# Start-up rework: operand load order, first query projection, construction of the block-diagonal token values, and per-batch token load

A Trainium2 kernel in Tile, reviewed for correctness before it was run.

## The reference

~~~python
import numpy as np
import jax
import jax.numpy as jnp
def _softmax(x, axis=-1):
    return jax.nn.softmax(x, axis=axis)
def _gelu(x):
    return jax.nn.gelu(x, approximate=True)
def _silu(x):
    return jax.nn.silu(x)
def _sigmoid(x):
    return jax.nn.sigmoid(x)
def _layernorm(x, axis=-1, eps=1e-05):
    m = jnp.mean(x, axis=axis, keepdims=True)
    v = jnp.var(x, axis=axis, keepdims=True)
    return (x - m) / jnp.sqrt(v + eps)
def _scatter_add(tgt, idx, src, axis=0):
    return tgt.at[idx].add(src)
def _segment_sum(src, seg, n):
    return jax.ops.segment_sum(src, seg, n)
kernel_name = 'mk_xattn_seq_d1_seqx_r2_59d396'
def setup_inputs(seed: int=0):
    np.random.seed(seed)
    _w = jnp.asarray
    def _rec_inputs():
        import jax
        import jax.numpy as jnp
        _rk = jax.random.key(seed)
        x = -0.0001548 + 1 * jax.random.normal(jax.random.fold_in(_rk, 1), (16, 100, 640), jnp.float32)
        _lenS = 100 - jax.random.randint(jax.random.fold_in(_rk, 7), (16,), 0, max(1, 100 // 4) + 1, jnp.int32)
        _lenS2 = 722 - jax.random.randint(jax.random.fold_in(_rk, 8), (16,), 0, max(1, 722 // 4) + 1, jnp.int32)
        _ctx_768P = jax.random.normal(jax.random.fold_in(_rk, 11), (16, 16, 384), jnp.float32)
        _ctx_768c = jax.random.dirichlet(jax.random.fold_in(_rk, 511), 0.3 * jnp.ones((16,), jnp.float32), (16, 722))
        _ctx_768t = jnp.einsum('bsk,bkd->bsd', _ctx_768c, _ctx_768P)
        _ctx_768t = _ctx_768t * jax.lax.rsqrt(jnp.mean(jnp.square(_ctx_768t)) + 1e-12) * 0.953939
        ctx_768 = 0.00141353 + 0.998943 * (_ctx_768t + 0.3 * jax.random.normal(jax.random.fold_in(_rk, 611), (16, 722, 384), jnp.float32))
        return (x, ctx_768)
    x, ctx_768 = _rec_inputs()
    def _L0_xattn_setup():
        import jax, jax.numpy as jnp
        import numpy as np
        HEADS = 8
        NUM_TOKENS = 4
        CROSS_ATTENTION_DIM = 384
        def _mha(q, k, v, heads=HEADS):
            B, Sq, H = q.shape
            Sk = k.shape[1]
            d = H // heads
            qh = q.reshape(B, Sq, heads, d).transpose(0, 2, 1, 3)
            kh = k.reshape(B, Sk, heads, d).transpose(0, 2, 1, 3)
            vh = v.reshape(B, Sk, heads, d).transpose(0, 2, 1, 3)
            scores = jnp.einsum('bhqd,bhkd->bhqk', qh, kh) * jnp.asarray(d, q.dtype) ** (-0.5)
            probs = jax.nn.softmax(scores, axis=-1)
            out = jnp.einsum('bhqk,bhkd->bhqd', probs, vh)
            return out.transpose(0, 2, 1, 3).reshape(B, Sq, H)
        key = jax.random.key(seed)
        ks = jax.random.split(key, 10)
        B, S, H, CAD, T = (4, 512, 640, CROSS_ATTENTION_DIM, NUM_TOKENS)
        sc = 0.02
        return {'hidden_states': jax.random.normal(ks[0], (B, S, H), jnp.float32), 'encoder_hidden_states': jax.random.normal(ks[1], (B, 77 + T, CAD), jnp.float32), 'Wq': jax.random.normal(ks[2], (H, H), jnp.float32) * sc, 'Wk': jax.random.normal(ks[3], (CAD, H), jnp.float32) * sc, 'Wv': jax.random.normal(ks[4], (CAD, H), jnp.float32) * sc, 'Wq_ca': jax.random.normal(ks[5], (T, H), jnp.float32) * sc, 'Wk_ca': jax.random.normal(ks[6], (CAD, H), jnp.float32) * sc, 'Wv_ca': jax.random.normal(ks[7], (CAD, H), jnp.float32) * sc, 'Wout': jax.random.normal(ks[8], (H, H), jnp.float32) * sc, 'b_out': jnp.zeros((H,), jnp.float32)}
    _L0_xattn_all = _L0_xattn_setup()
    _L0_xattn_in = {k: v for k, v in _L0_xattn_all.items() if k in ('Wq', 'Wk', 'Wv', 'Wq_ca', 'Wk_ca', 'Wv_ca', 'Wout', 'b_out')}
    del _L0_xattn_all
    return {'x': x, 'ctx_768': ctx_768, 'L0_xattn_Wq': _L0_xattn_in['Wq'], 'L0_xattn_Wk': _L0_xattn_in['Wk'], 'L0_xattn_Wv': _L0_xattn_in['Wv'], 'L0_xattn_Wq_ca': _L0_xattn_in['Wq_ca'], 'L0_xattn_Wk_ca': _L0_xattn_in['Wk_ca'], 'L0_xattn_Wv_ca': _L0_xattn_in['Wv_ca'], 'L0_xattn_Wout': _L0_xattn_in['Wout'], 'L0_xattn_b_out': _L0_xattn_in['b_out']}
def reference(x, ctx_768, L0_xattn_Wq, L0_xattn_Wk, L0_xattn_Wv, L0_xattn_Wq_ca, L0_xattn_Wk_ca, L0_xattn_Wv_ca, L0_xattn_Wout, L0_xattn_b_out):
    import jax
    import jax.numpy as jnp
    def _L0_xattn_ref(hidden_states, encoder_hidden_states, Wq, Wk, Wv, Wq_ca, Wk_ca, Wv_ca, Wout, b_out):
        import jax, jax.numpy as jnp
        import numpy as np
        HEADS = 8
        NUM_TOKENS = 4
        CROSS_ATTENTION_DIM = 384
        def _mha(q, k, v, heads=HEADS):
            B, Sq, H = q.shape
            Sk = k.shape[1]
            d = H // heads
            qh = q.reshape(B, Sq, heads, d).transpose(0, 2, 1, 3)
            kh = k.reshape(B, Sk, heads, d).transpose(0, 2, 1, 3)
            vh = v.reshape(B, Sk, heads, d).transpose(0, 2, 1, 3)
            scores = jnp.einsum('bhqd,bhkd->bhqk', qh, kh) * jnp.asarray(d, q.dtype) ** (-0.5)
            probs = jax.nn.softmax(scores, axis=-1)
            out = jnp.einsum('bhqk,bhkd->bhqd', probs, vh)
            return out.transpose(0, 2, 1, 3).reshape(B, Sq, H)
        residual = hidden_states
        unet_size = residual.shape[1]
        end_pos = encoder_hidden_states.shape[1] - NUM_TOKENS
        enc = encoder_hidden_states[:, :end_pos, :]
        ca = encoder_hidden_states[:, end_pos:, :]
        query = hidden_states @ Wq
        keyt = enc @ Wk
        valt = enc @ Wv
        hs = _mha(query, keyt, valt)
        ca_q1 = jnp.einsum('btc,th->bch', ca, Wq_ca)
        indices = np.linspace(0, CROSS_ATTENTION_DIM - 1, unet_size).astype(np.int64)
        ca_q1 = ca_q1[:, indices, :]
        ca_hs1 = _mha(ca_q1, residual, residual)
        ca_q2 = ca_hs1 @ Wq
        ca_k2 = ca @ Wk_ca
        ca_v2 = ca @ Wv_ca
        ca_hs2 = _mha(ca_q2, ca_k2, ca_v2)
        out = hs + ca_hs2
        out = out @ Wout + b_out
        out = out + residual
        return out
    x = _L0_xattn_ref(x, ctx_768, L0_xattn_Wq, L0_xattn_Wk, L0_xattn_Wv, L0_xattn_Wq_ca, L0_xattn_Wk_ca, L0_xattn_Wv_ca, L0_xattn_Wout, L0_xattn_b_out)
    return x
_drawn_inputs = setup_inputs
def setup_inputs(seed=0):
    import zlib
    import numpy as np
    out = dict(_drawn_inputs(seed))
    spreads = {'L0_xattn_b_out': (0.0, 0.1)}
    factors = {'L0_xattn_Wq': 8.0, 'L0_xattn_Wk': 8.0, 'L0_xattn_Wq_ca': 8.0, 'L0_xattn_Wk_ca': 8.0}
    for name, (base, spread) in spreads.items():
        noise = np.random.default_rng([zlib.crc32(name.encode()), seed]).standard_normal(out[name].shape)
        drawn = base * np.exp(spread * noise) if base else spread * noise
        out[name] = jnp.asarray(drawn.astype(out[name].dtype))
    for name, factor in factors.items():
        out[name] = (out[name] * factor).astype(out[name].dtype)
    return out
~~~

## The kernel before

This version passed the check below.

~~~python
from contextlib import ExitStack
import concourse.bass as bass
import concourse.tile as tile
from concourse import mybir
from concourse.masks import make_identity
from concourse._compat import with_exitstack
F32 = mybir.dt.float32
AF = mybir.ActivationFunctionType
ALU = mybir.AluOpType
AX = mybir.AxisListType
PSUM = bass.MemoryType.PSUM
B, S, H = 16, 100, 640
NH, D = 8, 80
CAD, T = 384, 4
SK = 722 - T
P = 128
HC = H // P
CC = CAD // P
KC = [(k, min(P, SK - k)) for k in range(0, SK, P)]
ROWS = NH * S
NB = ROWS // 32
OC = [(r, min(P, B * S - r)) for r in range(0, B * S, P)]
HT = NH * T
SCALE = float(D) ** -0.5
LOW = -3.0e38
HEADS = [range(c * P // D, ((c + 1) * P - 1) // D + 1) for c in range(HC)]
NHC = max(len(r) for r in HEADS)
PIECES = []
for h in range(NH):
    lo = h * D
    while lo < (h + 1) * D:
        c = lo // P
        hi = min((h + 1) * D, (c + 1) * P)
        PIECES.append((h, c, lo - h * D, lo - c * P, hi - lo))
        lo = hi
@with_exitstack
def kernel_body(
    ctx: ExitStack,
    tc: tile.TileContext,
    x: bass.AP,
    xt: bass.AP,
    enct: bass.AP,
    cat: bass.AP,
    cas: bass.AP,
    wq: bass.AP,
    wqt: bass.AP,
    wkt: bass.AP,
    wv: bass.AP,
    wqcat: bass.AP,
    wkca: bass.AP,
    wvca: bass.AP,
    wout: bass.AP,
    bout: bass.AP,
    out: bass.AP,
):
    nc = tc.nc
    const = ctx.enter_context(tc.tile_pool(name="const", bufs=1))
    inp = ctx.enter_context(tc.tile_pool(name="inp", bufs=2))
    qpool = ctx.enter_context(tc.tile_pool(name="qpool", bufs=1))
    ps2 = ctx.enter_context(tc.tile_pool(name="ps2", bufs=3, space=PSUM))
    ps1 = ctx.enter_context(tc.tile_pool(name="ps1", bufs=2, space=PSUM))
    def psum2(name):
        return ps2.tile([P, 2, 512], F32, tag="ps2", name=name)
    def psum1(name):
        return ps1.tile([P, 512], F32, tag="ps1", name=name)
    def load_x(p):
        xT = inp.tile([P, 2, HC, S], F32, tag="xT", name=f"xT_{p}")
        for j in range(2):
            nc.sync.dma_start(out=xT[:, j], in_=xt[2 * p + j])
        return xT
    def load_enc(b):
        enc = inp.tile([P, CC, SK], F32, tag="enc", name=f"enc_{b}")
        nc.sync.dma_start(out=enc, in_=enct[b])
        return enc
    wq_sb = const.tile([P, HC, H], F32, name="wq_sb")
    nc.scalar.dma_start(out=wq_sb, in_=wq.rearrange("(c p) n -> p c n", p=P))
    xT = load_x(0)
    wkt_sb = const.tile([D, NH, CAD], F32, name="wkt_sb")
    wv_sb = const.tile([P, CC, H], F32, name="wv_sb")
    wout_sb = const.tile([P, HC, H], F32, name="wout_sb")
    bias = const.tile([P, H], F32, name="bias")
    wca = const.tile([P, HC, NH, T], F32, name="wca")
    nc.gpsimd.memset(wca, 0.0)
    ident = const.tile([P, P], F32, name="ident")
    make_identity(nc, ident)
    mask = const.tile([P, NH], F32, name="mask")
    nc.vector.tensor_reduce(
        mask, ident.rearrange("p (b h t) -> p h b t", b=4, h=NH), AX.XY, ALU.add
    )
    hmask = const.tile([P, HC, NHC], F32, name="hmask")
    nc.gpsimd.memset(hmask, 1.0)
    for c in range(HC):
        first = c * P - HEADS[c][0] * D
        nc.gpsimd.affine_select(
            out=hmask[:, c], in_=hmask[:, c], compare_op=ALU.is_ge, fill=0.0,
            base=first, pattern=[[-D, NHC]], channel_multiplier=1,
        )
        nc.gpsimd.affine_select(
            out=hmask[:, c], in_=hmask[:, c], compare_op=ALU.is_ge, fill=0.0,
            base=D - 1 - first, pattern=[[D, NHC]], channel_multiplier=-1,
        )
    p2pads = []
    for j in range(4):
        p2 = const.tile([S, P], F32, name=f"p2pad_{j}")
        nc.gpsimd.memset(p2, 0.0)
        p2pads.append(p2)
    m = const.tile([P, HC, B, HT], F32, name="m")
    v2 = const.tile([P, B // 4, H], F32, name="v2")
    nc.gpsimd.memset(v2, 0.0)
    e1 = const.tile([P, ROWS], F32, name="e1")
    nc.gpsimd.memset(e1[96:, :], LOW)
    ys = []
    for j in range(2):
        y = const.tile([S, NH, HT + 1], F32, name=f"y_{j}")
        nc.gpsimd.memset(y[:, :, HT:], 1.0)
        ys.append(y)
    def project(p, xT):
        qT = qpool.tile([D, NH, 2, S], F32, tag="qT", name=f"qT_{p}")
        for n in range(HC):
            q_ps = psum1(f"q_ps_{p}_{n}")
            for c in range(HC):
                nc.tensor.matmul(
                    q_ps[:, : 2 * S].rearrange("p (j s) -> p j s", j=2),
                    wq_sb[:, c, n * P : (n + 1) * P],
                    xT[:, :, c, :],
                    start=(c == 0),
                    stop=(c == HC - 1),
                )
            qc = qpool.tile([P, 2, S], F32, tag="qc", name=f"qc_{p}_{n}", bufs=2)
            nc.vector.tensor_copy(qc.rearrange("p j s -> p (j s)"), q_ps[:, : 2 * S])
            for h, c, r, s, k in PIECES:
                if c == n:
                    nc.sync.dma_start(out=qT[r : r + k, h], in_=qc[s : s + k])
        g_ps = psum1(f"g_ps_{p}")
        for c in range(HC):
            nc.tensor.matmul(
                g_ps[:HT, : 2 * S].rearrange("p (j s) -> p j s", j=2),
                wca[:, c].rearrange("p h t -> p (h t)"),
                xT[:, :, c, :],
                start=(c == 0),
                stop=(c == HC - 1),
            )
        g = qpool.tile([HT, 2, S], F32, tag="g", name=f"g_{p}", bufs=2)
        nc.scalar.copy(g.rearrange("p j s -> p (j s)"), g_ps[:HT, : 2 * S])
        return qT, g
    def through_wk(p, qT):
        qks = [
            qpool.tile([P, CC, ROWS], F32, tag="qk", name=f"qk_{2 * p + j}", bufs=3)
            for j in range(2)
        ]
        for c in range(CC):
            for g in range(2):
                k_ps = psum2(f"qk_ps_{p}_{c}_{g}")
                for i in range(4):
                    nc.tensor.matmul(
                        k_ps[:, i // 2, (i % 2) * 2 * S : (i % 2 + 1) * 2 * S],
                        wkt_sb[:, 4 * g + i, c * P : (c + 1) * P],
                        qT[:, 4 * g + i].rearrange("d j s -> d (j s)"),
                        start=True,
                        stop=True,
                    )
                k_v = k_ps[:, :, : 4 * S].rearrange("p u (v j s) -> p u v j s", v=2, j=2)
                for j in range(2):
                    nc.scalar.copy(
                        qks[j][:, c, 4 * g * S : 4 * (g + 1) * S].rearrange(
                            "p (u v s) -> p u v s", u=2, v=2
                        ),
                        k_v[:, :, :, j, :],
                    )
        return qks
    with tc.tile_pool(name="setup", bufs=1) as setup:
        cat_sb = setup.tile([P, CC, B * T], F32, name="cat_sb")
        nc.scalar.dma_start(out=cat_sb, in_=cat.rearrange("p c b t -> p c (b t)"))
        wkca_sb = setup.tile([P, CC, H], F32, name="wkca_sb")
        nc.scalar.dma_start(out=wkca_sb, in_=wkca.rearrange("(c p) n -> p c n", p=P))
        wqt_sb = setup.tile([D, NH, H], F32, name="wqt_sb")
        nc.scalar.dma_start(out=wqt_sb, in_=wqt.rearrange("(h d) r -> d h r", d=D))
        nc.scalar.dma_start(out=wkt_sb, in_=wkt.rearrange("(h d) c -> d h c", d=D))
        for h, c, r, s, k in PIECES:
            nc.gpsimd.dma_start(
                out=wca[s : s + k, c, h, :], in_=wqcat[h * D + r : h * D + r + k, :]
            )
        enc = load_enc(0)
        wvca_sb = setup.tile([P, CC, H], F32, name="wvca_sb")
        nc.scalar.dma_start(out=wvca_sb, in_=wvca.rearrange("(c p) n -> p c n", p=P))
        nc.scalar.dma_start(out=wv_sb, in_=wv.rearrange("(c p) n -> p c n", p=P))
        nc.gpsimd.dma_start(out=bias, in_=bout[0].partition_broadcast(P))
        nc.scalar.dma_start(out=wout_sb, in_=wout.rearrange("(c p) n -> p c n", p=P))
        qT, g = project(0, xT)
        k2_ps = psum1("k2_ps")
        for h in range(NH):
            for c in range(CC):
                nc.tensor.matmul(
                    k2_ps[:D, h * B * T : (h + 1) * B * T],
                    wkca_sb[:, c, h * D : (h + 1) * D],
                    cat_sb[:, c, :],
                    start=(c == 0),
                    stop=(c == CC - 1),
                )
        k2T = setup.tile([D, NH, B * T], F32, name="k2T")
        nc.vector.tensor_copy(k2T.rearrange("d h n -> d (h n)"), k2_ps[:D, :])
        for c in range(HC):
            m_ps = psum1(f"m_ps_{c}")
            for h in range(NH):
                nc.tensor.matmul(
                    m_ps[:, h * B * T : (h + 1) * B * T],
                    wqt_sb[:, h, c * P : (c + 1) * P],
                    k2T[:, h, :],
                    start=True,
                    stop=True,
                )
            nc.vector.tensor_copy(
                m[:, c].rearrange("p b (h t) -> p h b t", h=NH),
                m_ps.rearrange("p (h b t) -> p h b t", h=NH, b=B),
            )
        qks = through_wk(0, qT)
        va_ps = psum2("va_ps")
        for c in range(CC):
            for n in range(2):
                nc.tensor.matmul(
                    va_ps[: B * T, n, : H // 2],
                    cat_sb[:, c, :],
                    wvca_sb[:, c, n * (H // 2) : (n + 1) * (H // 2)],
                    start=(c == 0),
                    stop=(c == CC - 1),
                )
        va = setup.tile([B * T, H], F32, name="va")
        nc.scalar.copy(
            va.rearrange("p (n f) -> p n f", n=2), va_ps[: B * T, :, : H // 2]
        )
        for b in range(B):
            for h in range(NH):
                r = (b % 4) * HT + h * T
                nc.sync.dma_start(
                    out=v2[r : r + T, b // 4, h * D : (h + 1) * D],
                    in_=va[b * T : (b + 1) * T, h * D : (h + 1) * D],
                )
    main = ctx.enter_context(tc.tile_pool(name="main", bufs=1))
    small = ctx.enter_context(tc.tile_pool(name="small", bufs=2))
    def token_queries(b):
        ca = small.tile([HT, S], F32, tag="ca", name=f"ca_{b}")
        for h in range(NH):
            nc.sync.dma_start(out=ca[h * T : (h + 1) * T, :], in_=cas[b])
        cad = main.tile([HT, NH, S], F32, tag="cad", name=f"cad_{b}")
        nc.gpsimd.tensor_tensor(
            cad,
            ca.unsqueeze(1).to_broadcast([HT, NH, S]),
            mask[:HT].unsqueeze(2).to_broadcast([HT, NH, S]),
            ALU.mult,
        )
        m2 = small.tile([P, HC, NHC, HT], F32, tag="m2", name=f"m2_{b}", bufs=1)
        nc.gpsimd.tensor_tensor(
            m2,
            m[:, :, b, :].unsqueeze(2).to_broadcast([P, HC, NHC, HT]),
            hmask.unsqueeze(3).to_broadcast([P, HC, NHC, HT]),
            ALU.mult,
        )
        return cad, m2
    vs = []
    for k, n in KC:
        v = main.tile([n, NH, D + 1], F32, name=f"v_{k}")
        nc.gpsimd.memset(v[:, :, D : D + 1], 1.0)
        vs.append(v)
    def wide(name):
        return main.tile([P, ROWS], F32, tag="wide", name=name, bufs=3)
    def over_partitions(top, name):
        turned = wide(f"turned_{name}").rearrange("p (b k) -> p b k", k=32)
        nc.vector.transpose(turned.rearrange("p b k -> p (b k)"), top)
        quad = small.tile([P, NB], F32, tag="quad", name=f"quad_{name}")
        nc.vector.tensor_reduce(quad, turned, AX.X, ALU.max)
        side = small.tile([32, 4, NB], F32, tag="side", name=f"side_{name}")
        for j in range(4):
            nc.vector.tensor_copy(side[:, j, :], quad[32 * j : 32 * j + 32, :])
        mx = small.tile([P, NB], F32, tag="mx", name=f"mx_{name}")
        for j in range(4):
            nc.vector.tensor_reduce(
                mx[32 * j : 32 * j + 32, :],
                side.rearrange("p q b -> p b q"),
                AX.X,
                ALU.max,
            )
        spread = wide(f"spread_{name}").rearrange("p (b k) -> p b k", k=32)
        nc.vector.tensor_copy(spread, mx.unsqueeze(2).to_broadcast([P, NB, 32]))
        over = wide(f"over_{name}")
        nc.vector.transpose(over, spread.rearrange("p b k -> p (b k)"))
        return over
    class Second:
        def __init__(self, b, xT, g, cad, m2):
            self.b, self.xT, self.g, self.cad, self.m2 = b, xT[:, b % 2], g[:, b % 2], cad, m2
        def softmax1(self):
            b = self.b
            s_ps = psum2(f"s1_ps_{b}")
            for n in range(2):
                nc.tensor.matmul(
                    s_ps[:S, n, : 4 * S],
                    self.g,
                    self.cad[:, 4 * n : 4 * n + 4, :].rearrange("p h s -> p (h s)"),
                    start=True,
                    stop=True,
                )
            nc.scalar.copy(
                e1[:S].rearrange("p (n r) -> p n r", n=2), s_ps[:S, :, : 4 * S]
            )
            over = over_partitions(e1, f"1_{b}")
            nc.vector.tensor_tensor(e1[:S], e1[:S], over[:S], ALU.subtract)
            nc.scalar.activation(e1[:S], e1[:S], AF.Exp, scale=SCALE)
        def values1(self):
            b = self.b
            y_ps = psum1(f"y_ps_{b}")
            for c in range(HC):
                lo, n = HEADS[c][0], len(HEADS[c])
                nc.tensor.matmul(
                    y_ps[:S, lo * HT : (lo + n) * HT],
                    self.xT[:, c, :],
                    self.m2[:, c, :n, :].rearrange("p h k -> p (h k)"),
                    start=(c == 0),
                    stop=(c == HC - 1),
                    skip_group_check=True,
                )
            self.y = ys[b % 2]
            nc.vector.tensor_copy(
                self.y[:, :, :HT],
                y_ps[:S, : NH * HT].rearrange("p (h k) -> p h k", h=NH),
            )
        def softmax2(self):
            b = self.b
            z_ps = psum1(f"z_ps_{b}")
            for h in range(NH):
                nc.tensor.matmul(
                    z_ps[:S, h * (HT + 1) : (h + 1) * (HT + 1)],
                    e1[:S, h * S : (h + 1) * S],
                    self.y[:, h, :],
                    start=True,
                    stop=True,
                )
            z_v = z_ps[:S, : NH * (HT + 1)].rearrange("p (h k) -> p h k", h=NH)
            rz = small.tile([S, NH], F32, tag="rz", name=f"rz_{b}")
            nc.vector.reciprocal(rz.unsqueeze(2), z_v[:, :, HT:])
            z = small.tile([S, NH, HT], F32, tag="z", name=f"z_{b}")
            nc.vector.tensor_tensor(
                z, z_v[:, :, :HT], rz.unsqueeze(2).to_broadcast([S, NH, HT]), ALU.mult
            )
            s2 = small.tile([S, NH, T], F32, tag="s2", name=f"s2_{b}")
            nc.vector.tensor_reduce(
                s2.rearrange("p h t -> p (h t)"),
                z.rearrange("p h k -> p k h"),
                AX.X,
                ALU.add,
            )
            mx = small.tile([S, NH], F32, tag="mx2", name=f"mx2_{b}")
            nc.vector.tensor_reduce(mx, s2, AX.X, ALU.max)
            e = small.tile([S, NH, T], F32, tag="e2", name=f"e2_{b}")
            nc.vector.tensor_tensor(
                e, s2, mx.unsqueeze(2).to_broadcast([S, NH, T]), ALU.subtract
            )
            nc.scalar.activation(e, e, AF.Exp, scale=SCALE)
            sm = small.tile([S, NH], F32, tag="sm2", name=f"sm2_{b}")
            nc.vector.tensor_reduce(sm, e, AX.X, ALU.add)
            nc.vector.reciprocal(sm, sm)
            j = b % 4
            nc.vector.tensor_tensor(
                p2pads[j][:, j * HT : (j + 1) * HT].rearrange("p (h t) -> p h t", t=T),
                e,
                sm.unsqueeze(2).to_broadcast([S, NH, T]),
                ALU.mult,
            )
        def transpose2(self):
            b = self.b
            t_ps = psum1(f"p2t_ps_{b}")
            nc.tensor.transpose(t_ps[:, :S], p2pads[b % 4], ident[:S, :S])
            self.p2T = small.tile([P, S], F32, tag="p2T", name=f"p2T_{b}")
            nc.vector.tensor_copy(self.p2T, t_ps[:, :S])
    hsTs = {}
    def hsT_of(r):
        if r not in hsTs:
            hsTs[r] = main.tile([P, HC, P], F32, tag="hsT", name=f"hsT_{r}", bufs=2)
        return hsTs[r]
    class Last:
        def __init__(self, b, hs, p2T):
            self.b, self.hs, self.p2T = b, hs, p2T
        def transpose(self):
            b, hs = self.b, self.hs
            c_ps = psum2(f"c_ps_{b}")
            for n in range(2):
                nc.tensor.matmul(
                    c_ps[:S, n, : H // 2],
                    self.p2T,
                    v2[:, b // 4, n * (H // 2) : (n + 1) * (H // 2)],
                    start=True,
                    stop=True,
                )
            hs_v = hs.rearrange("p (n f) -> p n f", n=2)
            nc.vector.tensor_tensor(hs_v, c_ps[:S, :, : H // 2], hs_v, ALU.add)
            t_ps = psum1(f"hst_ps_{b}")
            for c in range(HC):
                nc.tensor.transpose(
                    t_ps[:, c * S : (c + 1) * S],
                    hs[:, c * P : (c + 1) * P],
                    ident[:S, :S],
                )
            t_v = t_ps[:, : HC * S].rearrange("p (c s) -> p c s", c=HC)
            lo = b * S
            while lo < (b + 1) * S:
                r = lo // P
                hi = min((b + 1) * S, (r + 1) * P)
                nc.vector.tensor_copy(
                    hsT_of(r)[:, :, lo - r * P : hi - r * P],
                    t_v[:, :, lo - b * S : hi - b * S],
                )
                lo = hi
        def project(self):
            b = self.b
            for r, (lo, n) in enumerate(OC):
                if not b * S < lo + n <= (b + 1) * S:
                    continue
                xn = main.tile([n, H], F32, tag="xn", name=f"xn_{r}", bufs=2)
                nc.sync.dma_start(
                    out=xn, in_=x.rearrange("b s n -> (b s) n")[lo : lo + n]
                )
                nc.gpsimd.tensor_tensor(xn, xn, bias[:n], ALU.add)
                o_ps = psum2(f"o_ps_{r}")
                for c in range(HC):
                    for k in range(2):
                        nc.tensor.matmul(
                            o_ps[:n, k, : H // 2],
                            hsT_of(r)[:, c, :n],
                            wout_sb[:, c, k * (H // 2) : (k + 1) * (H // 2)],
                            start=(c == 0),
                            stop=(c == HC - 1),
                        )
                xv = xn.rearrange("p (n f) -> p n f", n=2)
                nc.vector.tensor_tensor(xv, o_ps[:n, :, : H // 2], xv, ALU.add)
                nc.gpsimd.dma_start(
                    out=out.rearrange("b s n -> (b s) n")[lo : lo + n], in_=xn
                )
    last = None
    tokens = token_queries(0)
    for b in range(B):
        p = b // 2
        second = Second(b, xT, g, *tokens)
        qk, e_in = qks[b % 2], enc
        if b % 2 == 0 and b + 2 < B:
            xT_next = load_x(p + 1)
        if b + 1 < B:
            enc = load_enc(b + 1)
            tokens = token_queries(b + 1)
        between = [
            [second.softmax1],
            [second.values1],
            [last.transpose] if last else [],
            [last.project] if last else [],
            [],
            [second.softmax2],
        ]
        st = []
        top = wide(f"top_{b}")
        for i, (k, n) in enumerate(KC):
            s_ps = psum2(f"s_ps_{b}_{i}")
            for c in range(CC):
                for n2 in range(2):
                    nc.tensor.matmul(
                        s_ps[:n, n2, : 4 * S],
                        e_in[:, c, k : k + n],
                        qk[:, c, n2 * 4 * S : (n2 + 1) * 4 * S],
                        start=(c == 0),
                        stop=(c == CC - 1),
                    )
            e = main.tile([n, ROWS], F32, tag="st", name=f"st_{b}_{i}", bufs=len(KC) + 1)
            nc.scalar.copy(
                e.rearrange("p (g r) -> p g r", g=2), s_ps[:n, :, : 4 * S]
            )
            st.append(e)
            if i == 1:
                nc.vector.tensor_tensor(top, st[0], st[1], ALU.max)
            elif i > 1:
                nc.vector.tensor_tensor(top[:n], top[:n], e, ALU.max)
            for stage in between[i]:
                stage()
        over = over_partitions(top, f"{b}")
        if b % 2 == 0 and b + 2 < B:
            qT, g_next = project(p + 1, xT_next)
        elif b + 1 < B:
            xT, g, qks = xT_next, g_next, through_wk(p + 1, qT)
        for i, (k, n) in enumerate(KC):
            v_ps = psum2(f"v_ps_{b}_{i}")
            for c in range(CC):
                for n2 in range(2):
                    nc.tensor.matmul(
                        v_ps[:n, n2, : 4 * D],
                        e_in[:, c, k : k + n],
                        wv_sb[:, c, n2 * 4 * D : (n2 + 1) * 4 * D],
                        start=(c == 0),
                        stop=(c == CC - 1),
                    )
            src = v_ps[:n, :, : 4 * D].rearrange("p g (h d) -> p g h d", d=D)
            dst = vs[i][:, :, :D].rearrange("p (g h) d -> p g h d", g=2)
            if i % 2:
                nc.vector.tensor_copy(dst, src)
            else:
                nc.scalar.copy(dst, src)
            nc.vector.tensor_tensor(st[i], st[i], over[:n], ALU.subtract)
            nc.scalar.activation(st[i], st[i], AF.Exp, scale=SCALE)
        second.transpose2()
        a_ps = psum2(f"a_ps_{b}")
        for h in range(NH):
            for i in range(len(KC)):
                nc.tensor.matmul(
                    a_ps[:S, h // 4, (h % 4) * (D + 1) : (h % 4 + 1) * (D + 1)],
                    st[i][:, h * S : (h + 1) * S],
                    vs[i][:, h, :],
                    start=(i == 0),
                    stop=(i == len(KC) - 1),
                )
        a_v = a_ps[:S, :, : 4 * (D + 1)].rearrange("p g (h e) -> p g h e", e=D + 1)
        rs = small.tile([S, 2, 4], F32, tag="rs", name=f"rs_{b}")
        nc.vector.reciprocal(rs.unsqueeze(3), a_v[:, :, :, D : D + 1])
        hs = main.tile([S, H], F32, tag="hs", name=f"hs_{b}")
        nc.vector.tensor_tensor(
            hs.rearrange("p (g h d) -> p g h d", g=2, h=4),
            a_v[:, :, :, :D],
            rs.unsqueeze(3).to_broadcast([S, 2, 4, D]),
            ALU.mult,
        )
        last = Last(b, hs, second.p2T)
    last.transpose()
    last.project()
def kernel(
    x,
    ctx_768,
    L0_xattn_Wq,
    L0_xattn_Wk,
    L0_xattn_Wv,
    L0_xattn_Wq_ca,
    L0_xattn_Wk_ca,
    L0_xattn_Wv_ca,
    L0_xattn_Wout,
    L0_xattn_b_out,
):
    import numpy as np
    import concourse.bacc as bacc
    from concourse.bass_utils import run_bass_kernel_spmd
    x, ctx = np.asarray(x), np.asarray(ctx_768)
    enc, ca = ctx[:, :SK], ctx[:, SK:]
    picked = np.linspace(0, CAD - 1, S).astype(np.int64)
    arrays = {
        "x": x,
        "xt": x.reshape(B, S, HC, P).transpose(0, 3, 2, 1),
        "enct": enc.reshape(B, SK, CC, P).transpose(0, 3, 2, 1),
        "cat": ca.reshape(B, T, CC, P).transpose(3, 2, 0, 1),
        "cas": ca[:, :, picked],
        "wq": np.asarray(L0_xattn_Wq),
        "wqt": np.asarray(L0_xattn_Wq).T,
        "wkt": np.asarray(L0_xattn_Wk).T,
        "wv": np.asarray(L0_xattn_Wv),
        "wqcat": np.asarray(L0_xattn_Wq_ca).T,
        "wkca": np.asarray(L0_xattn_Wk_ca),
        "wvca": np.asarray(L0_xattn_Wv_ca),
        "wout": np.asarray(L0_xattn_Wout),
        "bout": np.asarray(L0_xattn_b_out).reshape(1, H),
    }
    arrays = {f"in_{n}": np.ascontiguousarray(a) for n, a in arrays.items()}
    nc = bacc.Bacc("TRN2", target_bir_lowering=False, num_devices=1)
    args = [
        nc.dram_tensor(n, a.shape, mybir.dt.from_np(a.dtype), kind="ExternalInput").ap()
        for n, a in arrays.items()
    ]
    args.append(nc.dram_tensor("out_0", (B, S, H), F32, kind="ExternalOutput").ap())
    with tile.TileContext(nc) as tc:
        kernel_body(tc, *args)
    r = run_bass_kernel_spmd(nc, [arrays], core_ids=[0])
    return r.results[0]["out_0"]
~~~

## The change

The change shortens the kernel's start-up and removes many small DMAs. The first query projection runs with the contraction chunk outermost over five PSUM banks, so each chunk of Wq is used as soon as its own DMA lands, and the weight loads are issued in a new order. The block-diagonal `v2` is built by a 0/1 selection matmul on `va` followed by a head mask, in place of a memset and 128 small DMAs. Each pair of x slices, and the eight copies of the token rows, now arrive in one DMA each.

~~~diff
--- before.py
+++ after.py
@@ -64,18 +64,20 @@
     def psum1(name):
         return ps1.tile([P, 512], F32, tag="ps1", name=name)
     def load_x(p):
         xT = inp.tile([P, 2, HC, S], F32, tag="xT", name=f"xT_{p}")
-        for j in range(2):
-            nc.sync.dma_start(out=xT[:, j], in_=xt[2 * p + j])
+        nc.sync.dma_start(
+            out=xT, in_=xt[2 * p : 2 * p + 2].rearrange("b p c s -> p b c s")
+        )
         return xT
     def load_enc(b):
         enc = inp.tile([P, CC, SK], F32, tag="enc", name=f"enc_{b}")
         nc.sync.dma_start(out=enc, in_=enct[b])
         return enc
     wq_sb = const.tile([P, HC, H], F32, name="wq_sb")
-    nc.scalar.dma_start(out=wq_sb, in_=wq.rearrange("(c p) n -> p c n", p=P))
     xT = load_x(0)
+    for c in range(HC):
+        nc.scalar.dma_start(out=wq_sb[:, c], in_=wq[c * P : (c + 1) * P])
     wkt_sb = const.tile([D, NH, CAD], F32, name="wkt_sb")
     wv_sb = const.tile([P, CC, H], F32, name="wv_sb")
     wout_sb = const.tile([P, HC, H], F32, name="wout_sb")
     bias = const.tile([P, H], F32, name="bias")
@@ -105,9 +107,8 @@
         nc.gpsimd.memset(p2, 0.0)
         p2pads.append(p2)
     m = const.tile([P, HC, B, HT], F32, name="m")
     v2 = const.tile([P, B // 4, H], F32, name="v2")
-    nc.gpsimd.memset(v2, 0.0)
     e1 = const.tile([P, ROWS], F32, name="e1")
     nc.gpsimd.memset(e1[96:, :], LOW)
     ys = []
     for j in range(2):
@@ -115,23 +116,37 @@
         nc.gpsimd.memset(y[:, :, HT:], 1.0)
         ys.append(y)
     def project(p, xT):
         qT = qpool.tile([D, NH, 2, S], F32, tag="qT", name=f"qT_{p}")
-        for n in range(HC):
-            q_ps = psum1(f"q_ps_{p}_{n}")
-            for c in range(HC):
-                nc.tensor.matmul(
-                    q_ps[:, : 2 * S].rearrange("p (j s) -> p j s", j=2),
-                    wq_sb[:, c, n * P : (n + 1) * P],
-                    xT[:, :, c, :],
-                    start=(c == 0),
-                    stop=(c == HC - 1),
-                )
+        def product(q_ps, n, c):
+            nc.tensor.matmul(
+                q_ps.rearrange("p (j s) -> p j s", j=2),
+                wq_sb[:, c, n * P : (n + 1) * P],
+                xT[:, :, c, :],
+                start=(c == 0),
+                stop=(c == HC - 1),
+            )
+        def to_heads(q_ps, n):
             qc = qpool.tile([P, 2, S], F32, tag="qc", name=f"qc_{p}_{n}", bufs=2)
-            nc.vector.tensor_copy(qc.rearrange("p j s -> p (j s)"), q_ps[:, : 2 * S])
+            nc.vector.tensor_copy(qc.rearrange("p j s -> p (j s)"), q_ps)
             for h, c, r, s, k in PIECES:
                 if c == n:
                     nc.sync.dma_start(out=qT[r : r + k, h], in_=qc[s : s + k])
+        if p == 0:
+            two = [psum2(f"q_ps_{i}") for i in range(2)]
+            q_pss = [t[:, i, : 2 * S] for t in two for i in range(2)]
+            q_pss.append(psum1("q_ps_4")[:, : 2 * S])
+            for c in range(HC):
+                for n in range(HC):
+                    product(q_pss[n], n, c)
+            for n in range(HC):
+                to_heads(q_pss[n], n)
+        else:
+            for n in range(HC):
+                q_ps = psum1(f"q_ps_{p}_{n}")[:, : 2 * S]
+                for c in range(HC):
+                    product(q_ps, n, c)
+                to_heads(q_ps, n)
         g_ps = psum1(f"g_ps_{p}")
         for c in range(HC):
             nc.tensor.matmul(
                 g_ps[:HT, : 2 * S].rearrange("p (j s) -> p j s", j=2),
@@ -169,25 +184,25 @@
                     )
         return qks
     with tc.tile_pool(name="setup", bufs=1) as setup:
         cat_sb = setup.tile([P, CC, B * T], F32, name="cat_sb")
+        wkca_sb = setup.tile([P, CC, H], F32, name="wkca_sb")
+        wqt_sb = setup.tile([D, NH, H], F32, name="wqt_sb")
+        wvca_sb = setup.tile([P, CC, H], F32, name="wvca_sb")
+        nc.scalar.dma_start(out=wkt_sb, in_=wkt.rearrange("(h d) c -> d h c", d=D))
         nc.scalar.dma_start(out=cat_sb, in_=cat.rearrange("p c b t -> p c (b t)"))
-        wkca_sb = setup.tile([P, CC, H], F32, name="wkca_sb")
         nc.scalar.dma_start(out=wkca_sb, in_=wkca.rearrange("(c p) n -> p c n", p=P))
-        wqt_sb = setup.tile([D, NH, H], F32, name="wqt_sb")
-        nc.scalar.dma_start(out=wqt_sb, in_=wqt.rearrange("(h d) r -> d h r", d=D))
-        nc.scalar.dma_start(out=wkt_sb, in_=wkt.rearrange("(h d) c -> d h c", d=D))
         for h, c, r, s, k in PIECES:
             nc.gpsimd.dma_start(
                 out=wca[s : s + k, c, h, :], in_=wqcat[h * D + r : h * D + r + k, :]
             )
+        qT, g = project(0, xT)
         enc = load_enc(0)
-        wvca_sb = setup.tile([P, CC, H], F32, name="wvca_sb")
+        nc.scalar.dma_start(out=wqt_sb, in_=wqt.rearrange("(h d) r -> d h r", d=D))
+        nc.scalar.dma_start(out=wv_sb, in_=wv.rearrange("(c p) n -> p c n", p=P))
         nc.scalar.dma_start(out=wvca_sb, in_=wvca.rearrange("(c p) n -> p c n", p=P))
-        nc.scalar.dma_start(out=wv_sb, in_=wv.rearrange("(c p) n -> p c n", p=P))
         nc.gpsimd.dma_start(out=bias, in_=bout[0].partition_broadcast(P))
         nc.scalar.dma_start(out=wout_sb, in_=wout.rearrange("(c p) n -> p c n", p=P))
-        qT, g = project(0, xT)
         k2_ps = psum1("k2_ps")
         for h in range(NH):
             for c in range(CC):
                 nc.tensor.matmul(
@@ -227,21 +242,41 @@
         va = setup.tile([B * T, H], F32, name="va")
         nc.scalar.copy(
             va.rearrange("p (n f) -> p n f", n=2), va_ps[: B * T, :, : H // 2]
         )
-        for b in range(B):
-            for h in range(NH):
-                r = (b % 4) * HT + h * T
-                nc.sync.dma_start(
-                    out=v2[r : r + T, b // 4, h * D : (h + 1) * D],
-                    in_=va[b * T : (b + 1) * T, h * D : (h + 1) * D],
+        for g4 in range(B // 4):
+            rows = setup.tile([B * T, 4, NH, T], F32, name=f"rows_{g4}")
+            nc.gpsimd.tensor_copy(
+                rows,
+                ident[: B * T, g4 * 4 * T : (g4 + 1) * 4 * T]
+                .rearrange("p (b t) -> p b t", t=T)
+                .unsqueeze(2)
+                .to_broadcast([B * T, 4, NH, T]),
+            )
+            v_ps = psum2(f"v2_ps_{g4}")
+            for n in range(2):
+                nc.tensor.matmul(
+                    v_ps[:, n, : 4 * D],
+                    rows.rearrange("p b h t -> p (b h t)"),
+                    va[:, n * 4 * D : (n + 1) * 4 * D],
+                    start=True,
+                    stop=True,
+                )
+                nc.vector.tensor_tensor(
+                    v2[:, g4, n * 4 * D : (n + 1) * 4 * D].rearrange(
+                        "p (h d) -> p h d", d=D
+                    ),
+                    v_ps[:, n, : 4 * D].rearrange("p (h d) -> p h d", d=D),
+                    mask[:, 4 * n : 4 * n + 4].unsqueeze(2).to_broadcast([P, 4, D]),
+                    ALU.mult,
                 )
     main = ctx.enter_context(tc.tile_pool(name="main", bufs=1))
     small = ctx.enter_context(tc.tile_pool(name="small", bufs=2))
     def token_queries(b):
         ca = small.tile([HT, S], F32, tag="ca", name=f"ca_{b}")
-        for h in range(NH):
-            nc.sync.dma_start(out=ca[h * T : (h + 1) * T, :], in_=cas[b])
+        nc.sync.dma_start(
+            out=ca, in_=cas[b].unsqueeze(0).to_broadcast([NH, T, S])
+        )
         cad = main.tile([HT, NH, S], F32, tag="cad", name=f"cad_{b}")
         nc.gpsimd.tensor_tensor(
             cad,
             ca.unsqueeze(1).to_broadcast([HT, NH, S]),
~~~

## The check

The check is the build for the chip, then a run in the instruction-level simulator with its race detector on. The run must end, and the outputs must be finite and agree with the reference within bounds. The ways it can end:

A. it passes
B. a data race: two accesses to the same memory (SBUF, PSUM or DRAM) that nothing orders, a PSUM bank conflict among them
C. a semaphore race: a wait that different increments can meet, or an increment or clear that is not ordered with a wait and can change what the wait sees
D. deadlock or hang: instructions wait on each other for ever, whether the build finds the cycle, the simulator stops, or the run times out
E. NaN or inf turns up in an output or on the way
F. wrong values: finite, but they differ from the reference by more than the check allows
G. a read of memory that was never written or still holds another tile's data, or an access out of bounds
H. the build refuses the kernel: no space, an operand or instruction that the hardware rules do not allow, or a check of the builder such as low-precision accumulation
I. the chip stops the program with an error

## The review, before the run

**Token load (least trusted).** `nc.sync.dma_start(out=ca, in_=cas[b].unsqueeze(0).to_broadcast([NH, T, S]))` has a destination of [32, 100] and a source of [8, 4, 100] with steps 0, 100, 1. Element counts agree: 8·4·100 = 3200 = 32·100. Walking both in order puts copy h, token t on partition 4h+t, which is what the eight old DMAs wrote.

Every other DMA here has equal shapes on both sides, so a builder rule of equal shapes would refuse this one. A second danger is splitting the 32 partitions as 8×4 to match the source. The Trainium skill's DMA page says a non-leading SBUF dim that steps partitions mis-addresses. As written, the destination keeps its partitions in dim 0. The same page picks the engine count from the two sides' slowest dims separately and names a leading zero-stride broadcast, so differing dims look legal. The source repeats, but the destination names each element once.

**First projection.** Two `psum2` tiles give four banks and `psum1("q_ps_4")` a fifth. Each `q_pss[n]` uses 200 fp32 columns of its own bank. The five groups interleave, but no two share a bank, so `start=(c == 0)` clears nobody else's bits. Pools are unchanged: 3×2 + 2×1 = 8 banks. Two of three `ps2` slots and one of two `ps1` slots are held, and `g_ps_0` takes the other. The copies in `to_heads` wait only on matmuls and on two rotating `qc` slots, which the DMAs into `qT` free. There is no cycle. Names do not repeat: later pairs use `q_ps_{p}_{n}` with p ≥ 1.

**v2.** The memset is gone, so every byte must now be written. Four values of `g4` times two values of `n` write 320 columns each on all 128 partitions, covering [128, 4, 640].
- `rows[p, b, h, t]` is `ident[p, 16·g4 + 4b + t]`, so output partition 32b+4h+t receives `va` row (4·g4+b)·4+t. This is the old `r` mapping.
- `mask[p, h']` is 1 exactly when the head of p is h', for all 128 rows. `mask[:, 4 * n : 4 * n + 4]` matches the columns from 320n.
- The matmul is K=64, M=128, N=320 in one bank. Products with 1 and 0 on finite `va` keep the values; masked entries become zero.
- GpSimd reads and writes only SBUF for `rows`. VectorE takes one PSUM input (`v_ps`) and one SBUF input (`mask`).
- While VectorE reads bank 0 of `v_ps`, TensorE writes bank 1. Each read follows its matmul by dependency.

**x load.** `xt[2 * p : 2 * p + 2].rearrange("b p c s -> p b c s")` has shape [128, 2, 5, 100], equal to `xT`. The last two dims merge, which leaves three source dims with runs of 500 floats. The host array is (16, 128, 5, 100), so the layout is right.

**Wq chunks.** `wq_sb[:, c]` receives `wq[c * P : (c + 1) * P]`, the same placement as the old rearrange. All five are traced before `project(0, xT)`.

**Reordered loads.** `wkt_sb`, `cat_sb`, `wkca_sb` and the `wca` pieces precede their first use. `wqt_sb` precedes the `m_ps` matmuls, `wvca_sb` precedes `va_ps`, and `enc` precedes the main loop. The `wca` memset still comes before its DMAs and before the `g_ps` matmuls.

**Space.** `rows_0` to `rows_3` add 512 bytes per partition each to `setup`, about 43 KB in all. That pool closes before `main` opens, and `main` needs about 63 KB, so the peak does not grow.

**Races and semaphores.** There is no manual semaphore. All new accesses go through tiles, and reuse of `setup` memory by `main` is ordered as before.

**Numerics.** The order over c within each projection group is unchanged, so sums match the passing version.

Chances: A 68, B 2, C 1, D 3, E 1, F 4, G 3, H 17, I 1.

Forecast: A.

## The result

The version passed the check.

## An earlier try

An earlier version of this change was refused by the build:

~~~text
AssertionError: Memset output 0 (cad_115) accesses 96 partitions starting at partition 32; an SBUF/PSUM operand of a non-DMA instruction must start at partition 0 (up to 128 partitions), 64 (up to 64) or 32 or 96 (up to 32)
  line 605, in kernel: kernel_body(tc, *args)
  line 114, in kernel_body: nc.gpsimd.memset(cad[HT:], 0.0)
~~~

From that version to this one:

~~~diff
--- before.py
+++ after.py
@@ -81,7 +81,7 @@
     wv_sb = const.tile([P, CC, H], F32, name="wv_sb")
     wout_sb = const.tile([P, HC, H], F32, name="wout_sb")
     bias = const.tile([P, H], F32, name="bias")
-    wca = const.tile([P, HC, P], F32, name="wca")
+    wca = const.tile([P, HC, NH, T], F32, name="wca")
     nc.gpsimd.memset(wca, 0.0)
     ident = const.tile([P, P], F32, name="ident")
     make_identity(nc, ident)
@@ -110,8 +110,6 @@
     v2 = const.tile([P, B // 4, H], F32, name="v2")
     e1 = const.tile([P, ROWS], F32, name="e1")
     nc.gpsimd.memset(e1[96:, :], LOW)
-    cad = const.tile([P, NH, S], F32, name="cad")
-    nc.gpsimd.memset(cad[HT:], 0.0)
     ys = []
     for j in range(2):
         y = const.tile([S, NH, HT + 1], F32, name=f"y_{j}")
@@ -151,14 +149,14 @@
         g_ps = psum1(f"g_ps_{p}")
         for c in range(HC):
             nc.tensor.matmul(
-                g_ps[:, : 2 * S].rearrange("p (j s) -> p j s", j=2),
-                wca[:, c],
+                g_ps[:HT, : 2 * S].rearrange("p (j s) -> p j s", j=2),
+                wca[:, c].rearrange("p h t -> p (h t)"),
                 xT[:, :, c, :],
                 start=(c == 0),
                 stop=(c == HC - 1),
             )
-        g = qpool.tile([P, 2, S], F32, tag="g", name=f"g_{p}", bufs=2)
-        nc.scalar.copy(g.rearrange("p j s -> p (j s)"), g_ps[:, : 2 * S])
+        g = qpool.tile([HT, 2, S], F32, tag="g", name=f"g_{p}", bufs=2)
+        nc.scalar.copy(g.rearrange("p j s -> p (j s)"), g_ps[:HT, : 2 * S])
         return qT, g
     def through_wk(p, qT):
         qks = [
@@ -187,23 +185,23 @@
         return qks
     with tc.tile_pool(name="setup", bufs=1) as setup:
         cat_sb = setup.tile([P, CC, B * T], F32, name="cat_sb")
+        wkca_sb = setup.tile([P, CC, H], F32, name="wkca_sb")
+        wqt_sb = setup.tile([D, NH, H], F32, name="wqt_sb")
+        wvca_sb = setup.tile([P, CC, H], F32, name="wvca_sb")
+        nc.scalar.dma_start(out=wkt_sb, in_=wkt.rearrange("(h d) c -> d h c", d=D))
         nc.scalar.dma_start(out=cat_sb, in_=cat.rearrange("p c b t -> p c (b t)"))
-        wkca_sb = setup.tile([P, CC, H], F32, name="wkca_sb")
         nc.scalar.dma_start(out=wkca_sb, in_=wkca.rearrange("(c p) n -> p c n", p=P))
-        wqt_sb = setup.tile([D, NH, H], F32, name="wqt_sb")
-        nc.scalar.dma_start(out=wqt_sb, in_=wqt.rearrange("(h d) r -> d h r", d=D))
-        nc.scalar.dma_start(out=wkt_sb, in_=wkt.rearrange("(h d) c -> d h c", d=D))
         for h, c, r, s, k in PIECES:
             nc.gpsimd.dma_start(
-                out=wca[s : s + k, c, h * T : (h + 1) * T], in_=wqcat[h * D + r : h * D + r + k, :]
-            )
+                out=wca[s : s + k, c, h, :], in_=wqcat[h * D + r : h * D + r + k, :]
+            )
+        qT, g = project(0, xT)
         enc = load_enc(0)
-        wvca_sb = setup.tile([P, CC, H], F32, name="wvca_sb")
+        nc.scalar.dma_start(out=wqt_sb, in_=wqt.rearrange("(h d) r -> d h r", d=D))
+        nc.scalar.dma_start(out=wv_sb, in_=wv.rearrange("(c p) n -> p c n", p=P))
         nc.scalar.dma_start(out=wvca_sb, in_=wvca.rearrange("(c p) n -> p c n", p=P))
-        nc.scalar.dma_start(out=wv_sb, in_=wv.rearrange("(c p) n -> p c n", p=P))
         nc.gpsimd.dma_start(out=bias, in_=bout[0].partition_broadcast(P))
         nc.scalar.dma_start(out=wout_sb, in_=wout.rearrange("(c p) n -> p c n", p=P))
-        qT, g = project(0, xT)
         k2_ps = psum1("k2_ps")
         for h in range(NH):
             for c in range(CC):
@@ -278,8 +276,9 @@
         nc.sync.dma_start(
             out=ca, in_=cas[b].unsqueeze(0).to_broadcast([NH, T, S])
         )
+        cad = main.tile([HT, NH, S], F32, tag="cad", name=f"cad_{b}")
         nc.gpsimd.tensor_tensor(
-            cad[:HT],
+            cad,
             ca.unsqueeze(1).to_broadcast([HT, NH, S]),
             mask[:HT].unsqueeze(2).to_broadcast([HT, NH, S]),
             ALU.mult,
@@ -291,7 +290,7 @@
             hmask.unsqueeze(3).to_broadcast([P, HC, NHC, HT]),
             ALU.mult,
         )
-        return m2
+        return cad, m2
     vs = []
     for k, n in KC:
         v = main.tile([n, NH, D + 1], F32, name=f"v_{k}")
@@ -321,8 +320,8 @@
         nc.vector.transpose(over, spread.rearrange("p b k -> p (b k)"))
         return over
     class Second:
-        def __init__(self, b, xT, g, m2):
-            self.b, self.xT, self.g, self.m2 = b, xT[:, b % 2], g[:, b % 2], m2
+        def __init__(self, b, xT, g, cad, m2):
+            self.b, self.xT, self.g, self.cad, self.m2 = b, xT[:, b % 2], g[:, b % 2], cad, m2
         def softmax1(self):
             b = self.b
             s_ps = psum2(f"s1_ps_{b}")
@@ -330,7 +329,7 @@
                 nc.tensor.matmul(
                     s_ps[:S, n, : 4 * S],
                     self.g,
-                    cad[:, 4 * n : 4 * n + 4, :].rearrange("p h s -> p (h s)"),
+                    self.cad[:, 4 * n : 4 * n + 4, :].rearrange("p h s -> p (h s)"),
                     start=True,
                     stop=True,
                 )
@@ -473,7 +472,7 @@
     tokens = token_queries(0)
     for b in range(B):
         p = b // 2
-        second = Second(b, xT, g, tokens)
+        second = Second(b, xT, g, *tokens)
         qk, e_in = qks[b % 2], enc
         if b % 2 == 0 and b + 2 < B:
             xT_next = load_x(p + 1)
~~~

## Which parts matter

Each of these was run through the same check:

- the change without its part at lines 231 to 243 (from `for b in range(B):`) of the kernel before: read memory that it had not written, or went out of bounds ("RuntimeError: Attempt to read data for sbuf tensor v2_112 (id: 21) accessed memory that's partially uninitialized")

## Why

**`v2` without its memset.** The change drops `nc.gpsimd.memset(v2, 0.0)`. The only reader of `v2` is the matmul in `Last.transpose`, which takes `v2[:, b // 4, n * (H // 2) : (n + 1) * (H // 2)]`, all 128 partitions and half the columns at a time.

The old loop wrote 4 × 80 blocks, one head per four rows, which is one eighth of the tile; the memset supplied the rest. The new loop writes `v2[:, g4, n * 4 * D : (n + 1) * 4 * D]` on every partition for four values of `g4` and two of `n`: 4 × 2 × 320 columns, the whole [128, 4, 640].

The run with that part left out decides this. With the old DMAs kept and the memset gone, the simulator stopped on a read of `v2_112` that was "partially uninitialized".

**The values in `v2`.** `rows` repeats identity columns, so output partition 32b + 4h + t receives `va` row (4·g4 + b)·4 + t, as the old `r` did. Multiplying by `mask[:, 4 * n : 4 * n + 4]` then zeroes the columns of other heads.

That mask is needed for the numbers. `p2pads` is zero only in the blocks of other batches, so inside one batch's 32 rows nothing else separates the heads. A plain copy out of PSUM would leave no unwritten byte and still add all heads together (not run).

**Partition starts.** The earlier try kept `cad` at 128 partitions and cleared `cad[HT:]`: 96 partitions from partition 32, where only 32 are allowed. The build refused it. In this version `cad` is `[HT, NH, S]`, written in full by one `tensor_tensor`, and `g` has HT rows as well, so the score matmul contracts over 32 partitions and needs no padding. The new compute operands (`rows`, `ident[: B * T, ...]`, `v2`, `mask`) all start at partition 0.

**Interleaved projection groups.** With c outermost, five accumulation groups are open at once. `q_pss` puts them in five banks: two per `psum2` tile, each group in its own 512-column half, and one in `psum1`. So `start=(c == 0)` of one group cannot clear another's written bits.

Two 200-column groups would fit into one bank. The Trainium skill's PSUM page says the second group's first matmul would then clear the first group's bits, and the first group's next product would overwrite its partial sum (not run). Slots suffice too: two of three `ps2` and one of two `ps1`. Five `psum1` tiles would need slots that are freed only by copies standing after the last chunk in the code (not run).

**The merged DMAs.** The `ca` load has a [32, 100] destination and an [8, 4, 100] source. Both hold 3200 elements, and the walk order gives copy h, token t to partition 4h + t. The passing run shows that the build takes unequal shapes here and that the outputs agree with the reference within the check's bounds. The earlier try could not show this, because it stopped at line 114, before any token load was traced. The `xT` load has equal shapes on both sides.

**Load order.** Each reordered load is still traced before its first reader: the `wq_sb` chunks before `project(0, xT)`, `wqt_sb` before the `m_ps` matmuls, `wvca_sb` before `va_ps`. The tile dependencies then order them.

**Not settled.** Only the part with `v2` and the `ca` load was left out in a run. That the bank layout, the mask and the partition order of `ca` are each needed is read from the code. No timing is shown, so nothing says that start-up became faster.

## On a chip

The simulator pass leaves open whether an fp32 matmul on the chip returns the selected `va` rows bit for bit; nothing shown settles that. By the Trainium skill's DMA page, the leading zero-stride dimension of 8 in the `ca` source confines that DMA to at most 8 engines, which concerns speed and not values.

## The review in hindsight

The forecast was right. The deciding step was "The memset is gone, so every byte must now be written", followed by the count of four `g4` times two `n` times 320 columns on 128 partitions. The run with the `v2` part left out fails on exactly that point. The mapping from `rows` to the old `r` and the count of banks for the interleaved projection also hold.

One suspicion stayed open. The review ranked the `ca` DMA as least trusted and gave 17 in 100 to a build refusal, arguing that differing dims "look legal". No line of the code closes that question, since every other DMA has equal shapes; the passing run does.

The review says that masked entries become zero, but not why they must. Without the fact that `p2pads` does not separate heads within one batch, a reader could take the mask for mere tidiness.

## What to carry to other kernels

When a change removes a memset, count the bytes that the remaining writers cover and compare them with what the reader takes; a writer of diagonal blocks alone leaves unwritten memory, as the run with the `v2` part left out shows. When padding is cleared from partition 32, check the partition count: a compute operand may cover only 32 partitions from there, and shrinking the tile to the rows in use avoids the clear. When a loop nest is turned so that several accumulation groups are open at once, give each its own PSUM bank, since a group's first matmul clears the written bits of its whole bank in the quadrants it touches.
